# A change to a kernel

A Trainium2 kernel in raw Bass. Each change is traced through the code before it is run; then its result is given, and at the end why.

## The inputs

The reference program's inputs, by name, type and shape:

~~~text
x: float32 [128, 64, 128]
ctx_1024: float32 [128, 64, 128]
mask_Bx1xSxS2_ik1: int32 [128, 1, 64, 64]
L0_attn_Wq: float32 [128, 128]
L0_attn_Wk: float32 [128, 128]
L0_attn_Wv: float32 [128, 128]
L0_attn_Wo: float32 [128, 128]
L0_attn_rel_emb: float32 [511, 8]
L0_ffn_Wr: float32 [128, 8]
L0_ffn_br: float32 [8]
L0_ffn_W1: float32 [8, 128, 256]
L0_ffn_b1: float32 [8, 256]
L0_ffn_W2: float32 [8, 256, 256]
L0_ffn_b2: float32 [8, 256]
L0_ffn_W3: float32 [8, 256, 128]
L0_ffn_b3: float32 [8, 128]
L1_attn_W_omega: float32 [128, 128]
L1_attn_b_omega: float32 [128]
L1_attn_log_scale: float32 [128]
L1_attn_ln_gamma: float32 [512]
L1_attn_ln_beta: float32 [512]
L1_attn_W1: float32 [256, 512]
L1_attn_b1: float32 [256]
L1_attn_W2: float32 [128, 256]
L1_attn_b2: float32 [128]
L1_xattn_wq: float32 [128, 128]
L1_xattn_wk: float32 [128, 128]
L1_xattn_wv: float32 [128, 128]
L1_xattn_wo: float32 [128, 128]
L1_xattn_bo: float32 [128]
L1_ffn_w_router: float32 [128]
L1_ffn_W1: float32 [128, 512]
L1_ffn_b1: float32 [512]
L1_ffn_W2: float32 [512, 128]
L1_ffn_b2: float32 [128]
~~~

## The kernel

This version passes the check below. Parts that the changes do not touch are left out, as marked.

~~~python
import numpy as np
import concourse.bass as bass
from concourse import mybir
from contextlib import ExitStack
F32 = mybir.dt.float32
BF16 = mybir.dt.bfloat16
I32 = mybir.dt.int32
U32 = mybir.dt.uint32
ALU = mybir.AluOpType
ACT = mybir.ActivationFunctionType
AX = mybir.AxisListType
BATCH, SEQ, D = 128, 64, 128
# ... lines 13 to 15 left out
PARTS = 128
TILES = BATCH * SEQ // PARTS
PER_CHUNK = 4
CHUNKS = TILES // PER_CHUNK
CTOK = PER_CHUNK * PARTS
CSEQ = 2 * PER_CHUNK
SCORES = PAIRS * 2 * SEQ
EXPERTS, HID = 8, 256
WAVES, WTILES, GROUP, RING = 4, TILES // 4, 2, 4
PERIOD = GROUP * RING
BLOCKS = -(-((2 * WTILES * PARTS + EXPERTS * (PARTS - 1)) // PARTS) // PERIOD) * PERIOD
FF = 512
VCOL = DH + 1
QUADS = HEADS // 4
# ... lines 30 to 41 left out
def constants():
# ... lines 43 to 50 left out
    for b in range(2):
        rows = slice(SEQ * b, SEQ * b + SEQ)
# ... lines 53 to 64 left out
def need(eng, sem, count):
    if isinstance(count, int) and count <= 0:
        return
    eng.wait_ge(sem, count)
def inside(n, count):
    return not isinstance(n, int) or 0 <= n < count
def sweep(eng, count, lead, lag, step, period=2, split=False):
    first = -(-(lag + 2) // period) * period
    rounds = (count - lead - first) // period
    call = step if split else lambda k, ph, r, base: step(k, ph)
    for k in range(-lead, first):
        call(k, k % period, 0, k)
    with eng.Fori(0, rounds) as r:
        for u in range(period):
            call(r * period + (first + u), u, r, first + u)
    for k in range(first + period * rounds, count + lag):
        call(k, k % period, 0, k)
# ... lines 82 to 85 left out
class Mem:
# ... lines 87 to 92 left out
        for sem in self.old:
            self.nc.release_semaphore(sem)
    def clear_old(self, engine):
        nums = sorted(sem.num for sem in self.old)
        for n in nums:
            if n - 1 not in nums:
                end = next(e for e in range(n + 1, 257) if e not in nums)
                engine.sem_clear(range(n, end))
    def sb(self, name, shape, dt=F32):
        return self.stack.enter_context(self.nc.sbuf_tensor(f"{self.tag}_{name}", list(shape), dt))
    def ps(self, name, shape, dt=F32):
        return self.stack.enter_context(self.nc.psum_tensor(f"{self.tag}_{name}", list(shape), dt))
    def sem(self, name):
        self.g.sems.append(self.nc.alloc_semaphore(f"{self.tag}_{name}"))
        return self.g.sems[-1]
def bc(ap, *shape):
    return ap.to_broadcast(list(shape))
def moments(v, dve, g, half, sq, var, s_v, s_var, part=slice(0, TILES), done=0):
    even, odd, mean = g.stat[:, part, 1], g.stat[:, part, 4], g.mean[:, part]
    half, sq, var = half[:, part], sq[:, part], var[:, part]
    v.tensor_tensor(mean, even, odd, ALU.add).then_inc(s_v, 1)
    v.tensor_tensor(half, even, odd, ALU.subtract).then_inc(s_v, 1)
    v.tensor_tensor(var, g.stat[:, part, 2], g.stat[:, part, 5], ALU.add).then_inc(s_v, 1)
    dve.wait_ge(s_v, done + 3)
    v.tensor_scalar(mean, mean, 0.5, None, ALU.mult).then_inc(s_v, 1)
    v.tensor_tensor(sq, half, half, ALU.mult).then_inc(s_v, 1)
    v.tensor_scalar(var, var, 1.0 / D, LN_EPS, ALU.mult, ALU.add).then_inc(s_v, 1)
    dve.wait_ge(s_v, done + 6)
# ... lines 121 to 126 stand in the diff
        per = TILES // pieces
        half, sq, var = (m.sb(n, [PARTS, TILES]) for n in ("half", "sq", "var"))
        w = m.sb("w", [PARTS, D])
        xn = m.sb("xn", [PARTS, 3, CTOK])
        p_t, p_q = (m.ps(n, [PARTS, 2, CTOK]) for n in ("p_t", "p_q"))
        s_const, s_w, s_stat, s_set = (m.sem(n) for n in (
# ... lines 133 to 140 stand in the diff
                m.clear_old(sp)
                for q in range(pieces):
                    sp.dma_start(g.x[:, q * per:(q + 1) * per, :],
                                 io["x"][:, q * per:(q + 1) * per, :]).then_inc(s_x[q], 16)
                    if q == 0:
# ... lines 146 to 163 stand in the diff
                v = nc.vector
                def stats(p):
                    for t in range(*parts[p]):
                        if t % per == 0:
                            dve.wait_ge(s_x[t // per], 16)
                        v.bn_stats(g.stat[:, t, :], g.x[:, t, :]).then_inc(s_stat, 1)
                def variance(p):
                    dve.wait_ge(s_stat, parts[p][1])
                    moments(v, dve, g, half, sq, var, s_v, s_var, slice(*parts[p]), 6 * p)
                def inverse(p):
# ... lines 174 to 207 stand in the diff
            @block.scalar
            def _(act):
                def root(p):
# ... lines 211 to 241 stand in the diff
                                                       xn[:, n % 3, u * D:(u + 1) * D],
                                                       g.const[:, C_ID:C_ID + 128])
                        last.then_inc(s_tr, 1)
                turn(0)
                pe.wait_ge(s_w, 16)
                for n in range(CHUNKS):
                    turn(n + 1)
                    pe.wait_ge(s_src, n + 1)
                    need(pe, s_qt, n - 1)
                    nc.tensor.matmul(p_q[:, n % 2, :], w[:], g.kt[:, n * CTOK:(n + 1) * CTOK],
                                     start=True, stop=True).then_inc(s_proj, 1)
def norm_block(nc, g, tag, loads=()):
    with ExitStack() as stack:
# ... lines 255 to 259 left out
        with nc.Block() as block:
# ... lines 261 to 266 left out
            def _(dve):
# ... lines 268 to 270 left out
                v.reciprocal(g.rstd[:], half[:]).then_inc(s_v, 1)
# ... lines 272 to 275 left out
def turned_rows(io, first):
    rows = io["ctx_t"].rearrange("(r n) t -> n r t", r=QUADS)
    return rows[:, :, bass.ds(first, CTOK)]
class Ahead:
    def __init__(self, nc, m):
        self.w = m.sb("w", [PARTS, 3, D])
        self.ctx = m.sb("ctx", [PARTS, 4, CTOK])
        self.s_w = nc.alloc_semaphore("ahead_weights_in")
# ... lines 284 to 306 left out
def context_block(nc, g, io):
    LEAD = 2
    with ExitStack() as stack:
# ... lines 310 to 312 left out
        xn, src = m.sb("xn", [PARTS, 2, CTOK]), m.sb("src", [PARTS, 2, CTOK])
        p_t, p_q, p_k, p_v = (m.ps(n, [PARTS, 2, CTOK]) for n in ("p_t", "p_q", "p_k", "p_v"))
        s_v, s_var, s_root, s_rstd = (m.sem(n) for n in ("vector_step", "variance", "root", "rstd_ready"))
        s_xn, s_tr, s_src, s_q, s_k, s_val, s_qk, s_kk, s_vk, s_ones = (m.sem(n) for n in (
            "xn_ready", "transposed", "src_ready", "queries_done", "keys_done", "values_done",
            "queries_kept", "keys_kept", "values_kept", "ones_set"))
        with nc.Block() as block:
# ... lines 320 to 335 left out
            def _(dve):
# ... lines 337 to 342 left out
                def normed(n):
                    if n < CHUNKS:
                        need(dve, s_tr, n - 1)
                        for u in range(PER_CHUNK):
                            t = n * PER_CHUNK + u
                            v.tensor_scalar(xn[:, n % 2, u * D:(u + 1) * D], g.x[:, t, :],
                                            g.mean[:, t:t + 1], g.rstd[:, t:t + 1],
                                            ALU.subtract, ALU.mult).then_inc(s_xn, 1)
                moments(v, dve, g, half, sq, var, s_v, s_var)
                dve.wait_ge(s_root, 1)
                v.reciprocal(g.rstd[:], half[:]).then_inc(s_rstd, 1)
                dve.wait_ge(s_rstd, 1)
# ... lines 355 to 362 left out
            def _(act):
# ... lines 364 to 369 left out
                def source(n):
                    if n < CHUNKS:
                        act.wait_ge(s_tr, n + 1)
                        need(act, s_q, n - 1)
                        nc.scalar.copy(src[:, n % 2, :], p_t[:, n % 2, :]).then_inc(s_src, 1)
# ... lines 375 to 377 left out
                for k in range(CHUNKS):
                    source(k + 1)
                    act.wait_ge(s_q, k + 1)
                    nc.scalar.copy(g.qt[:, k * CTOK:(k + 1) * CTOK], p_q[:, k % 2, :]).then_inc(s_qk, 1)
                    keys(k + LEAD)
            @block.tensor
            def _(pe):
# ... lines 385 to 395 left out
                def turn(n):
                    if n < CHUNKS:
                        pe.wait_ge(s_xn, PER_CHUNK * (n + 1))
# ... lines 399 to 403 left out
                        last.then_inc(s_tr, 1)
# ... lines 405 to 407 left out
                for k in range(CHUNKS):
                    turn(k + 1)
                    pe.wait_ge(s_src, k + 1)
# ... lines 411 to 414 left out
def bias_block(nc, g, io):
    with ExitStack() as stack:
        m = Mem(nc, stack, "bias", g)
        GROUP = 4
        GROUPS = SEQ // GROUP
# ... lines 420 to 425 left out
        s_w, s_kv, s_kept, s_turned = (m.sem(n) for n in (
# ... lines 427 to 433 left out
        with nc.Block() as block:
# ... lines 435 to 464 left out
            def _(pe):
                for h in range(PAIRS):
                    pe.wait_ge(s_rel[h % 2], 16 * (h // 2 + 1))
                    for q in range(GROUPS):
# ... lines 469 to 478 left out
                        if q % 8 == 3:
# ... lines 480 to 485 left out
                            rows = g.kt[:, n * CTOK:(n + 1) * CTOK]
# ... lines 487 to 494 left out
            def _(act):
                def pair(h):
                    for q in range(0, GROUPS, 2):
# ... lines 498 to 501 left out
                        if q % 8 == 6:
                            n = 2 * h + q // 8
                            act.wait_ge(s_kv, n + 1)
                            nc.scalar.copy(g.kt[:, bass.ts(n, CTOK)], p_k[:, q // 8, :]).then_inc(s_kept, 1)
                repeat(act, PAIRS, pair)
            @block.vector
            def _(dve):
                def pair(h):
                    for q in range(1, GROUPS, 2):
# ... lines 511 to 514 left out
                        if q % 8 == 5:
                            n = 2 * h + q // 8
                            dve.wait_ge(s_kv, n + 1)
                            nc.vector.transpose(
                                g.v2[:, bass.ts(n, CSEQ), :, :, 0:DH].rearrange("p b h r d -> p (b h) r d"),
                                p_v[:, q // 8, :]).then_inc(s_turned, 1)
                for h in range(PAIRS):
                    pair(h)
def core_block(nc, g, io, tag, wo=None, bo=None, bias=False, mask=None, ahead=False, project=False):
    with ExitStack() as stack:
        m = Mem(nc, stack, tag, g)
        SLOTS, RING, PERIOD, MASKS = 3, 6, 12, 3
# ... lines 527 to 536 left out
        outs = 1 if wo or project else 2
# ... lines 538 to 553 left out
            bow = m.sb("bo", [PARTS, D])
        if project:
            half, sq, var = (m.sb(n, [PARTS, TILES]) for n in ("half", "sq", "var"))
            xn = m.sb("xn", [PARTS, 3, CTOK])
# ... lines 558 to 565 stand in the diff
            s_lead = [m.sem(f"leading_bias_in{n}") for n in range(2)]
            s_banks, s_laid = m.sem("banks_written"), m.sem("bias_laid")
            def score_bank(slot, half):
                return p_s[:, slot, half, :].rearrange("p (b h n c) -> p h n b c", b=2, h=2, c=SEQ // 2)
# ... lines 570 to 577 left out
        GROUPS = TILES // 2
        adjusts = 1 if bias else 0
        extra = 16
        with nc.Block() as block:
            @block.sync
            def _(sp):
# ... lines 584 to 590 left out
                def masks(n, place):
                    need(sp, s_shut, n - MASKS + 1)
                    for jh in range(HALVES):
                        sp.dma_start(mt[:, place, jh, :, :], mask_rows(io[mask], jh, n)
                                     ).then_inc(s_mask[place], 16)
                def group(n, ph):
# ... lines 597 to 615 left out
                    if inside(n, GROUPS):
# ... lines 617 to 621 left out
                        for hh in range(4):
                            rows = slice(32 * hh, 32 * hh + 32)
# ... lines 624 to 626 left out
                if not ahead:
                    sweep(sp, GROUPS, 6 if project else 0, 1, group, 6)
                    if project:
                        sp.wait_ge(g.s_cleared, 16 * WAVES)
                    return
                for k in range(GROUPS + 1):
# ... lines 633 to 637 left out
                    if done > 0 and done % 4 == 0:
                        sp.wait_ge(s_kst, 4 * done)
                        part = slice((done - 4) * 4 * SEQ, done * 4 * SEQ)
                        sp.dma_start(g.kt[:, part], io["ctx_t"][:, part]).then_inc(g.s_ahead, 16)
                sp.wait_ge(s_kst, 4 * GROUPS)
                part = slice((GROUPS - 4) * 4 * SEQ, GROUPS * 4 * SEQ)
                sp.dma_start(g.kt[:, part], io["ctx_t"][:, part]).then_inc(g.s_ahead, 16)
            @block.gpsimd
            def _(pool):
# ... lines 647 to 660 stand in the diff
                    n, par = k + 1, (ph + 1) % 2
                    if inside(n, TILES):
                        need(pool, s_top2, n + 1)
                        need(pool, s_shift, n - 1)
                        nc.gpsimd.tensor_tensor(
                            spread[:, par, :, :],
                            bc(top2[:, par, :].rearrange("p (n o) -> p n o", o=1), PARTS, 16, 32),
                            bc(g.delta[:].rearrange("p (o c) -> p o c", o=1), PARTS, 16, 32),
                            ALU.mult).then_inc(s_spread, 1)
                    if bo and ph % 4 == 0 and inside(k, TILES):
                        xt = g.x[:, bass.ds(k, 4), :]
                        nc.gpsimd.tensor_tensor(
                            xt, xt, bc(bow[:].rearrange("p (o d) -> p o d", o=1), PARTS, 4, D),
                            ALU.add).then_inc(s_bo, 4)
                    n = k - 2
                    if not wo and inside(n, TILES):
                        xt = g.x[:, bass.ds(n, 1), :].rearrange("p o d -> p (o d)")
# ... lines 678 to 686 stand in the diff
                else:
                    sweep(pool, TILES, 1, 2, step, PERIOD)
            @block.vector
            def _(dve):
                v = nc.vector
                if mask:
                    v.tensor_copy(ident16[:], g.const[:, C_ID:C_ID + 128]).then_inc(s_id, 1)
                last_lag = 8 if wo else 4
                if project:
                    moments(v, dve, g, half, sq, var, s_v, s_var)
# ... lines 697 to 702 stand in the diff
                        place = (ph + 6) // 4 % 3
                        need(dve, s_ctx[place], 16 * (r + (base + 6) // PERIOD))
                        v.transpose(
                            g.v2[:, bass.ds(c * 2, CSEQ), :, :, 0:DH].rearrange("p b h r d -> p (b h) d r"),
                            g.turned[:, place, :]).then_inc(s_turned, 2)
                    n = k + 4
                    if mask and ph % 2 == 0 and inside(n, TILES):
                        gs = ((ph + 4) // 2) % 2
                        place = ((ph + 4) // 2) % MASKS
                        rounds = r * (PERIOD // 6) + (base + 4 - 2 * place) // 6
                        need(dve, s_mask[place], rounds * 32 + 32)
                        need(dve, s_sc, n - 2)
                        v.tensor_scalar(shut[:, gs, :, :, :], mt[:, place, :, :, :], 0, SHUT,
# ... lines 716 to 718 left out
                    if inside(n, TILES):
                        need(dve, s_sc, n + 1)
                        if bias and sub == 0:
                            need(dve, s_extra[gs], (n - 2 * gs) * (extra // 4) + extra)
                        if bias:
# ... lines 724 to 750 left out
                    if wo and ph % 4 == 3 and inside(done, TILES):
                        xt = g.x[:, bass.ds(done, 4), :].rearrange("p t d -> p (t d)")
# ... lines 753 to 756 left out
                    if inside(n, TILES):
                        need(dve, s_rs, n + 1)
                        need(dve, s_ot if wo else s_x, n - RING + 1)
                        v.tensor_tensor(
                            on[:, (ph - 1) % RING, :].rearrange("p (h d) -> p h d", d=DH),
# ... lines 762 to 785 stand in the diff
                        nc.scalar.activation(
                            prob[:, par, :, :, :, :, :].rearrange("p g b h r i -> p (g b h r i)"),
                            p_s[:, ph % SLOTS, :, :].rearrange("p g c -> p (g c)"),
                            ACT.Exp, scale=SM_SCALE).then_inc(s_prob, 1)
                    n = k + SLOTS
                    if bias and inside(n, TILES):
                        gs = ((ph + SLOTS) // 2) % 2
                        if isinstance(k, int) and k < 0:
# ... lines 794 to 799 left out
                    if par == 0 and inside(n, TILES):
                        need(act, s_sc, n - 2)
                        for hh in range(4):
                            nc.scalar.activation(
                                kst[:, ((ph + 4) // 2) % 2, :, :, 32 * hh:32 * hh + 32],
                                g.kt[:, bass.ds(n * 2 * SEQ, 4 * SEQ)].rearrange(
                                    "p (b h j) -> p b h j", h=2, j=32),
                                ACT.Identity, scale=g.const[:, C_HEAD + hh:C_HEAD + hh + 1]
                                ).then_inc(s_kst, 1)
                    n = k + 3
                    if par == 1 and inside(n, TILES):
                        need(act, s_sc, n - 2)
                        if project:
                            need(act, s_src, n - (ph + 3) % 4 + 4)
                        for c in range(2):
                            nc.scalar.activation(
                                qm[:, ((ph + 3) // 2) % 2, :, c * SEQ:c * SEQ + SEQ],
                                g.qt[:, bass.ds(n * 2 * SEQ, 4 * SEQ)].rearrange(
                                    "p (b i) -> p b i", i=SEQ),
                                ACT.Identity, scale=g.const[:, C_QUAD + c:C_QUAD + c + 1]
                                ).then_inc(s_q, 1)
                    n = k - 5
                    if wo and ph % 4 == 1 and inside(n, TILES):
# ... lines 823 to 833 stand in the diff
                if bias:
                    for slot in range(SLOTS):
                        last = mm(p_s[:, slot, 0, :].rearrange("p (r c) -> p r c", r=4), g.neg[:],
                                  bc(g.neg[:].rearrange("p (o c) -> p o c", o=1), PARTS, 4, PARTS),
# ... lines 838 to 841 left out
                if not project:
# ... lines 843 to 845 left out
                def step(k, ph):
                    if inside(k, TILES):
                        par, slot = ph % 2, ph % SLOTS
                        need(pe, s_spread, k + 1)
                        for half in range(HALVES):
                            last = mm(p_s[:, slot, half, :].rearrange(
                                          "p (b h c) -> p b h c", b=2, h=2), g.neg[:],
                                      bc(spread[:, par, 8 * half:8 * half + 8, :].rearrange(
# ... lines 854 to 858 left out
                    if inside(n, TILES):
# ... lines 860 to 877 left out
                        for b in range(2):
                            for jh in range(HALVES):
                                at = (2 * b + jh) * 2 * SEQ
                                for half in range(HALVES):
                                    rows = slice(64 * half, 64 * half + 64)
# ... lines 883 to 919 left out
                            last = mm(p_y[:, u * D:u * D + D], ot[:, u * D:u * D + D], w[:],
                                      start=u == 0, stop=True, skip_group_check=True)
                        last.then_inc(s_y, 4)
                    c = k + 7
# ... lines 924 to 929 stand in the diff
                                                       xn[:, place, u * D:(u + 1) * D],
                                                       g.const[:, C_ID:C_ID + 128])
                        last.then_inc(s_tr, 4)
                sweep(pe, TILES, 7 if project else 2, 6, step, PERIOD)
def norm_chunk(nc, g, xn, n, sem):
    for u in range(PER_CHUNK):
        t = n * PER_CHUNK + u
        nc.vector.tensor_scalar(xn[:, u * D:(u + 1) * D], g.x[:, t, :], g.mean[:, bass.ts(t, 1)],
                                g.rstd[:, bass.ts(t, 1)], ALU.subtract, ALU.mult).then_inc(sem, 1)
def fetch_wait(pool, g, w):
    for n in range(RING):
        pool.wait_ge(g.s_st[n], 16 * ((w + 1) * BLOCKS // PERIOD))
def fetch(nc, g, w, tiles):
    for t in tiles:
        for j in range(2):
            nc.gpsimd.indirect_dma_start(
                g.yg[:, w % 2, t, j, :], None, g.ys_dram[w],
                bass.IndirectOffsetOnAxis(ap=g.index[:, w, j, t:t + 1], axis=0)
                ).then_inc(g.s_back[w][t // PER_CHUNK], 16)
def combine(nc, dve, g, s_acc, s_stat, w, q, first=0):
    v = nc.vector
    dve.wait_ge(g.s_back[w][q], 16 * 2 * PER_CHUNK)
    for j in range(2):
# ... lines 953 to 958 left out
        dve.wait_ge(s_acc, 2 * ((w - first) * PER_CHUNK + q) + j + 1)
# ... lines 960 to 978 left out
def prepare(nc, dve, g, s_memory, s_rate, s_prep, s_w1g, s_wsums, p_b, p_m, p_c):
# ... lines 980 to 1000 left out
    for f in range(4):
        v.tensor_tensor(a.w1g[:, f, :], a.w1g[:, f, :], a.wmean[:], ALU.subtract).then_inc(s_prep, 1)
def owners(nc, owner, base, count, engine):
    _, values = nc.values_load_multi_w_load_instructions(
        owner[0:1, bass.ds(base, count)], engines=(engine,), min_val=0, max_val=EXPERTS - 1,
        skip_runtime_bounds_check_because="a count of at most 8, cut to 7 where it is made")
    return values
def experts_block(nc, g, io):
    WCHUNKS = WTILES // PER_CHUNK
    with ExitStack() as stack:
# ... lines 1011 to 1015 left out
        lean = m.sb("lean", [PARTS, TILES])
        xn = m.sb("xn", [PARTS, WAVES, WTILES, D])
# ... lines 1018 to 1023 left out
        best, best2, first = (m.sb(n, [PARTS, WTILES]) for n in ("best", "best2", "first"))
        gap = m.sb("gap", [PARTS, WAVES, WTILES])
        tot, run, place = (m.sb(n, [PARTS, EXPERTS, WTILES]) for n in ("tot", "run", "place"))
# ... lines 1027 to 1045 left out
        s_b, s_b12, s_b12k, s_lean, s_merged, s_mkept = (m.sem(n) for n in (
# ... lines 1047 to 1050 left out
        s_v, s_var, s_root, s_rstd = (m.sem(n) for n in ("vector_step", "variance", "root", "rstd_ready"))
        s_xn, s_xn_too, s_tr, s_xt, s_lg, s_r, s_gap, s_hot, s_share, s_pre, s_index = (m.sem(n) for n in (
# ... lines 1053 to 1064 left out
        with nc.Block() as block:
            @block.sync
            def _(sp):
# ... lines 1068 to 1074 left out
                def load(i):
# ... lines 1076 to 1079 left out
                    rows = g.xs_dram[w][q * GROUP * PARTS:(q + 1) * GROUP * PARTS, :]
                    sp.dma_start(xb[:, i % RING, :, :], rows.rearrange("(b p) d -> p b d", p=PARTS)
                                 ).then_inc(s_ld[i % RING], 16)
                def store(i):
                    w, q = i // groups, i % groups
                    sp.wait_ge(s_e, GROUP * (i + 1))
                    rows = g.ys_dram[w][q * GROUP * PARTS:(q + 1) * GROUP * PARTS, :]
# ... lines 1087 to 1096 left out
            def _(pool):
                pool.wait_ge(g.s_cleared, 16 * WAVES)
                def dispatch(w):
                    pool.wait_ge(s_xn, WTILES // 2 * (w + 1))
                    pool.wait_ge(s_xn_too, WTILES // 2 * (w + 1))
                    pool.wait_ge(s_index, w + 1)
                    for t in range(WTILES):
                        for j in range(2):
                            nc.gpsimd.indirect_dma_start(
                                g.xs_dram[w], bass.IndirectOffsetOnAxis(ap=index[:, w, j, t:t + 1], axis=0),
                                xn[:, w, t, :], None).then_inc(s_out[w], 16)
# ... lines 1108 to 1116 left out
            def _(pe):
                mm = nc.tensor.matmul
                def turn(w, c):
                    i = w * WCHUNKS + c
                    pe.wait_ge(s_xn, 2 * (i + 1))
                    pe.wait_ge(s_xn_too, 2 * (i + 1))
# ... lines 1123 to 1126 left out
                    last.then_inc(s_tr, 1)
# ... lines 1128 to 1229 left out
            def _(act):
                def normed(w, c):
                    for u in range(PER_CHUNK // 2):
                        t = w * WTILES + c * PER_CHUNK + u
                        nc.scalar.activation(xn[:, w, c * PER_CHUNK + u, :], g.x[:, t, :], ACT.Identity,
                                             bias=lean[:, t:t + 1], scale=g.rstd[:, t:t + 1]
                                             ).then_inc(s_xn, 1)
                def keep(w, c):
                    act.wait_ge(s_tr, w * WCHUNKS + c + 1)
# ... lines 1239 to 1261 left out
                act.wait_ge(s_lean, 1)
# ... lines 1263 to 1292 left out
            def _(dve):
                v = nc.vector
                v.scalar_tensor_tensor(lean[:], g.mean[:], -1.0, g.rstd[:], ALU.mult, ALU.mult
                                       ).then_inc(s_lean, 1)
# ... lines 1297 to 1304 left out
                def normed(w):
                    for c in range(WCHUNKS):
                        for u in range(PER_CHUNK // 2, PER_CHUNK):
                            t = c * PER_CHUNK + u
                            at = w * WTILES + t
                            v.tensor_scalar(xn[:, w, t, :], g.x[:, at, :], g.mean[:, at:at + 1],
                                            g.rstd[:, at:at + 1], ALU.subtract, ALU.mult
                                            ).then_inc(s_xn_too, 1)
                def choose(w):
# ... lines 1314 to 1327 left out
                    v.tensor_tensor(gap[:, w, :], best2[:], best[:], ALU.subtract).then_inc(s_gap, 1)
# ... lines 1329 to 1366 left out
                def rows(base, u, e):
# ... lines 1368 to 1429 left out
                part = slice(0, 2 * WTILES)
                moments(v, dve, g, half, sq, var, s_v, s_var, part)
                dve.wait_ge(s_root, 1)
                v.reciprocal(g.rstd[:, part], half[:, part]).then_inc(s_rstd, 1)
                dve.wait_ge(s_rstd, 1)
                v.scalar_tensor_tensor(g.offset[:, part], g.mean[:, part], -1.0, g.rstd[:, part],
                                       ALU.mult, ALU.mult).then_inc(s_rstd, 1)
# ... lines 1437 to 1439 left out
def memory_block(nc, g, io):
    with ExitStack() as stack:
# ... lines 1442 to 1447 left out
        xn = m.sb("xn", [PARTS, 4, CTOK])
        summed = m.sb("summed", [PARTS, 2, CTOK])
        turns, whole, part, size = (m.sb(n, [PARTS, CTOK]) for n in (
# ... lines 1451 to 1466 left out
        S = {n: m.sem(n) for n in (
            "quarter", "added", "rows_stat", "row_step", "row_var", "row_root", "row_rstd",
            "offset", "xn", "summed",
            "sum_kept", "phi", "turns", "whole", "part", "wave", "cm", "mem", "prod", "ret",
            "bn", "var_step", "var", "root", "rinv", "diag", "turned", "turn_kept", "mixed",
            "hidden", "gelu", "out", "plus", "xs", "x", "stats")}
# ... lines 1473 to 1481 left out
        with nc.Block() as block:
# ... lines 1483 to 1551 left out
            def _(act):
# ... lines 1553 to 1558 left out
                for k in STEPS:
# ... lines 1560 to 1571 left out
                    if inside(n, CHUNKS):
                        need(act, S["part"], n + 1)
                        need(act, S["prod"], 2 * (n - 1))
                        A(sin[:, n % 2, :], part[:], ACT.Sin, scale=-TURN).then_inc(S["wave"], 1)
                        A(size[:], part[:], ACT.Abs).then_inc(S["wave"], 1)
# ... lines 1577 to 1587 left out
                    if inside(n, CHUNKS):
# ... lines 1589 to 1593 left out
                        for u in range(PER_CHUNK):
                            t = n * PER_CHUNK + u
                            A(xn[:, n % 4, u * D:(u + 1) * D], g.x[:, t, :], ACT.Identity,
                              scale=g.rstd[:, t:t + 1], bias=offset[:, t:t + 1]).then_inc(S["xn"], 1)
# ... lines 1598 to 1631 left out
            def _(dve):
                v = nc.vector
                for k in STEPS:
                    n = k + 1
                    if inside(n, CHUNKS):
# ... lines 1637 to 1646 left out
                        v.tensor_tensor(c[:, :, 3, :], by_tile(by_cos[:, 1, :]),
                                        by_tile(by_sin[:, 0, :]), ALU.subtract).then_inc(S["ret"], 1)
                    q = k + 2
                    if inside(q, CHUNKS):
# ... lines 1651 to 1658 left out
                        v.scalar_tensor_tensor(part[:], whole[:], MAGIC, turns[:],
                                               ALU.subtract, ALU.subtract).then_inc(S["part"], 1)
# ... lines 1661 to 1699 left out
                    if k in SETTLED:
# ... lines 1701 to 1703 left out
                        v.reciprocal(g.rstd[:, span], mean_half[:, span]).then_inc(S["row_rstd"], 1)
# ... lines 1705 to 1707 left out
                    if inside(j, CHUNKS):
                        need(dve, S["x"], j + 1)
                        for u in range(PER_CHUNK):
                            t = j * PER_CHUNK + u
                            v.bn_stats(g.stat[:, t, :], g.x[:, t, :]).then_inc(S["stats"], 1)
# ... lines 1713 to 1720 left out
def depths_block(nc, g, io, out):
    with ExitStack() as stack:
# ... lines 1723 to 1726 left out
        xn = m.sb("xn", [PARTS, TILES, D])
# ... lines 1728 to 1733 left out
        rows = m.sb("rows", [PARTS, SEQ])
# ... lines 1735 to 1741 left out
        S = {n: m.sem(n) for n in (
            "order_in", "scales", "xn", "dot", "score", "transposed",
            "xt", "hidden", "gelu", "out", "kept", "twice", "rows_done", "rows", "sig", "step",
            "weights", "turned", "weight", "res", "stored")}
        ROWS_AT, TURN_AT, TWICE_AT = 5, 9, 5
        tiles = lambda k: slice(k * PER_CHUNK, (k + 1) * PER_CHUNK)
        with nc.Block() as block:
# ... lines 1749 to 1757 left out
            def _(pe):
                mm = nc.tensor.matmul
                pe.wait_ge(g.depths.s_in, 16 * len(g.depths.loads))
                def turn(n):
                    pe.wait_ge(S["xn"], PER_CHUNK * (n + 1))
# ... lines 1763 to 1805 left out
            def _(act):
# ... lines 1807 to 1813 left out
                for k in range(CHUNKS):
# ... lines 1815 to 1817 left out
                    for f in range(NF):
                        act.wait_ge(S["hidden"], k * NF + f + 1)
                        A(gel[:, k % 2, f, :], p_h[:, f, :], ACT.Gelu_apprx_tanh,
                          bias=b1[:, f:f + 1]).then_inc(S["gelu"], 1)
                    if k == ROWS_AT:
                        act.wait_ge(S["rows"], 1)
                        A(sig[:], rows[:], ACT.Sigmoid).then_inc(S["sig"], 1)
                    for c in (2 * (k - TWICE_AT), 2 * (k - TWICE_AT) + 1):
                        if inside(c, CHUNKS):
                            act.wait_ge(S["scales"], 2)
                            act.wait_ge(S["dot"], TILES)
                            act.wait_ge(S["xn"], PER_CHUNK * (c + 1))
                            for u in range(PER_CHUNK):
                                t = c * PER_CHUNK + u
                                last = A(g.x[:, t, :], g.x[:, t, :], ACT.Identity,
                                         scale=raised[:, t:t + 1], bias=offset[:, t:t + 1])
                            last.then_inc(S["twice"], 1)
            @block.vector
            def _(dve):
                v = nc.vector
                def normed(k):
                    for t in range(k * PER_CHUNK, (k + 1) * PER_CHUNK):
                        v.tensor_scalar(xn[:, t, :], g.x[:, t, :], g.mean[:, t:t + 1],
                                        g.rstd[:, t:t + 1], ALU.subtract, ALU.mult
                                        ).then_inc(S["xn"], 1)
# ... lines 1843 to 1863 left out
                v.tensor_scalar(raised[:], g.rstd[:], 1.0, None, ALU.add).then_inc(S["scales"], 1)
# ... lines 1865 to 1880 left out
                v.tensor_copy(rows[:], p_r[:, 0:SEQ]).then_inc(S["rows"], 1)
# ... lines 1882 to 1884 left out
                v.tensor_tensor(ahead[:], others, own, ALU.is_gt).then_inc(S["step"], 1)
                kept(4)
                v.tensor_tensor(same[:], others, own, ALU.is_equal).then_inc(S["step"], 1)
# ... lines 1888 to 1890 left out
                v.tensor_tensor(same[:], same[:], tri[:], ALU.mult).then_inc(S["step"], 1)
                dve.wait_ge(S["step"], 3)
                v.tensor_tensor(ahead[:], ahead[:], same[:], ALU.add).then_inc(S["step"], 1)
                dve.wait_ge(S["step"], 4)
                kept(6)
                v.tensor_reduce(rank[:], ahead[:], AX.X, ALU.add).then_inc(S["step"], 1)
# ... lines 1897 to 1915 left out
def program(nc, io, out, stages=99):
    with ExitStack() as stack:
# ... lines 1918 to 1925 left out
        g.mean, g.rstd = m.sb("mean", [PARTS, TILES]), m.sb("rstd", [PARTS, TILES])
        g.xs_dram = [nc.dram_tensor(f"rows_to_experts{n}", (BLOCKS * PARTS, D), F32).ap() for n in range(WAVES)]
        g.ys_dram = [nc.dram_tensor(f"rows_of_experts{n}", (BLOCKS * PARTS, D), F32).ap()
                     for n in range(WAVES)]
        g.zero = m.sb("zero", [PARTS, D])
        g.s_cleared = nc.alloc_semaphore("rows_cleared")
        with ExitStack() as attention:
            a = Mem(nc, attention, "attn")
            g.qt, g.kt = a.sb("qt", [PARTS, BATCH * SEQ]), a.sb("kt", [PARTS, BATCH * SEQ])
# ... lines 1935 to 1937 left out
                g.qi = Mem(nc, places, "place").sb("qi", [PARTS, SEQ, BATCH])
# ... lines 1939 to 1979 left out
                g.qt, g.kt = a.sb("qt", [PARTS, BATCH * SEQ]), a.sb("kt", [PARTS, BATCH * SEQ])
# ... lines 1981 to 2040 left out
def kernel(**inputs):
# ... lines 2042 to 2045 left out
    io = {k: nc.dram_tensor(f"in_{k}", v.shape, mybir.dt.from_np(v.dtype), kind="ExternalInput").ap()
# ... lines 2047 to 2052 left out
~~~

## The check

Each version is built for the chip and then run in the instruction-level simulator with its race detector on. The run must end, and the outputs must be finite and agree with the reference within bounds. A version can fail by a data race, a semaphore race, a deadlock, NaN or inf, wrong values, a read of memory that it has not written, or a refusal by the build. The simulator fills memory that was never written with NaN and refuses most reads of bytes that still belong to an earlier tile.

## Change 1, to the kernel above

~~~diff
--- before.py
+++ after.py
@@ -121,6 +121,7 @@
     v.scalar_tensor_tensor(var, sq, 0.25, var, ALU.mult, ALU.add).then_inc(s_var, 1)
 def start_block(nc, g, io, wq):
     parts = ((0, 8), (8, 16), (16, 32), (32, 48), (48, 64))
+    part_of = [p for p, (first, end) in enumerate(parts) for _ in range(first, end, PER_CHUNK)]
     with ExitStack() as stack:
         m = Mem(nc, stack, "start", g)
         pieces = 8
@@ -133,8 +134,11 @@
             "constants_in", "weights_in", "stats_done", "constants_set"))
         s_x = [m.sem(f"x_in{n}") for n in range(pieces)]
         s_v, s_var, s_root, s_rstd = (m.sem(n) for n in ("vector_step", "variance", "root", "rstd_ready"))
-        s_xn, s_tr, s_src, s_proj, s_qt, s_qi = (m.sem(n) for n in (
-            "xn_ready", "transposed", "source_kept", "queries_done", "queries_kept", "queries_by_place"))
+        s_xn, s_xn_act, s_xn_pool = (m.sem(n) for n in ("xn_ready", "xn_third", "xn_fourth"))
+        s_tr, s_src, s_proj, s_qt, s_qi = (m.sem(n) for n in (
+            "transposed", "source_kept", "queries_done", "queries_kept", "queries_by_place"))
+        lean = m.sb("lean", [PARTS, TILES])
+        s_lean = m.sem("lean_ready")
         with nc.Block() as block:
             @block.sync
             def _(sp):
@@ -146,18 +150,32 @@
                         sp.dma_start(g.const[:], io["const"]).then_inc(s_const, 16)
                     if q == 1:
                         sp.dma_start(w[:], io[wq]).then_inc(s_w, 16)
+                sp.wait_ge(s_set, 1)
+                for rows in g.xs_dram[:2]:
+                    sp.dma_start(
+                        rows.rearrange("(p r) d -> p r d", p=PARTS),
+                        bc(g.zero[:].rearrange("p (o d) -> p o d", o=1), PARTS, BLOCKS, D)
+                        ).then_inc(g.s_cleared, 16)
             @block.gpsimd
             def _(pool):
                 nc.gpsimd.memset(g.zero[:], 0.0).then_inc(s_set, 1)
-                for p, (first, end) in enumerate(parts):
-                    pool.wait_ge(s_rstd, p + 1)
-                    for n in range(first // PER_CHUNK, end // PER_CHUNK):
+                def normed(n):
+                    if n < CHUNKS:
+                        pool.wait_ge(s_rstd, part_of[n] + 1)
                         need(pool, s_tr, n - 2)
-                        for u in range(PER_CHUNK):
-                            t = n * PER_CHUNK + u
-                            nc.gpsimd.tensor_scalar(
-                                xn[:, n % 3, u * D:(u + 1) * D], g.x[:, t, :], g.mean[:, t:t + 1],
-                                g.rstd[:, t:t + 1], ALU.subtract, ALU.mult).then_inc(s_xn, 1)
+                        t = n * PER_CHUNK + 3
+                        nc.gpsimd.tensor_scalar(
+                            xn[:, n % 3, 3 * D:], g.x[:, t, :], g.mean[:, t:t + 1],
+                            g.rstd[:, t:t + 1], ALU.subtract, ALU.mult).then_inc(s_xn_pool, 1)
+                normed(0)
+                normed(1)
+                for n in range(CHUNKS):
+                    normed(n + 2)
+                    pool.wait_ge(s_qt, n + 1)
+                    nc.gpsimd.tensor_copy(
+                        g.qi[:, :, n * CSEQ:(n + 1) * CSEQ].rearrange("p i b -> p b i"),
+                        g.qt[:, n * CTOK:(n + 1) * CTOK].rearrange("p (b i) -> p b i", i=SEQ)
+                        ).then_inc(s_qi, 1)
                 nc.gpsimd.memset(g.v2[:, :, :, :, DH], 1.0).then_inc(s_set, 1)
             @block.vector
             def _(dve):
@@ -174,34 +192,38 @@
                     part = slice(*parts[p])
                     dve.wait_ge(s_root, p + 1)
                     v.reciprocal(g.rstd[:, part], half[:, part]).then_inc(s_rstd, 1)
-                def by_place(first, end):
+                    dve.wait_ge(s_rstd, p + 1)
+                    v.scalar_tensor_tensor(lean[:, part], g.mean[:, part], -1.0, g.rstd[:, part],
+                                           ALU.mult, ALU.mult).then_inc(s_lean, 1)
+                def normed(first, end):
                     for n in range(first, end):
-                        dve.wait_ge(s_qt, n + 1)
-                        v.tensor_copy(
-                            g.qi[:, :, n * CSEQ:(n + 1) * CSEQ].rearrange("p i b -> p b i"),
-                            g.qt[:, n * CTOK:(n + 1) * CTOK].rearrange("p (b i) -> p b i", i=SEQ)
-                            ).then_inc(s_qi, 1)
+                        need(dve, s_tr, n - 2)
+                        for u in range(2):
+                            t = n * PER_CHUNK + u
+                            v.tensor_scalar(xn[:, n % 3, u * D:(u + 1) * D], g.x[:, t, :], g.mean[:, t:t + 1],
+                                            g.rstd[:, t:t + 1], ALU.subtract, ALU.mult).then_inc(s_xn, 1)
                 stats(0)
                 variance(0)
                 stats(1)
                 inverse(0)
+                normed(0, 2)
                 variance(1)
                 stats(2)
                 inverse(1)
+                normed(2, 4)
                 variance(2)
-                by_place(0, 1)
+                stats(3)
                 inverse(2)
-                by_place(1, 2)
-                stats(3)
-                by_place(2, 3)
+                normed(4, 6)
                 variance(3)
-                by_place(3, 6)
+                normed(6, 8)
+                stats(4)
                 inverse(3)
-                stats(4)
+                normed(8, 10)
                 variance(4)
-                by_place(6, 10)
+                normed(10, 12)
                 inverse(4)
-                by_place(10, CHUNKS)
+                normed(12, CHUNKS)
                 dve.wait_ge(s_const, 16)
                 v.tensor_copy(g.neg[:], g.const[:, C_NEG:C_NEG + 128]).then_inc(s_set, 1)
                 v.tensor_copy(g.delta[:], g.const[:, C_DELTA:C_DELTA + 32]).then_inc(s_set, 1)
@@ -211,31 +233,44 @@
                     part = slice(*parts[p])
                     act.wait_ge(s_var, p + 1)
                     nc.scalar.activation(half[:, part], var[:, part], ACT.Sqrt).then_inc(s_root, 1)
+                def normed(n):
+                    if n < CHUNKS:
+                        act.wait_ge(s_lean, part_of[n] + 1)
+                        need(act, s_tr, n - 2)
+                        t = n * PER_CHUNK + 2
+                        nc.scalar.activation(xn[:, n % 3, 2 * D:3 * D], g.x[:, t, :], ACT.Identity,
+                                             bias=lean[:, t:t + 1], scale=g.rstd[:, t:t + 1]
+                                             ).then_inc(s_xn_act, 1)
                 def source(n):
                     if n < CHUNKS:
                         act.wait_ge(s_tr, n + 1)
                         nc.scalar.copy(g.kt[:, n * CTOK:(n + 1) * CTOK], p_t[:, n % 2, :]).then_inc(s_src, 1)
                 def queries(first, end):
                     for n in range(first, end):
+                        normed(n + 2)
                         source(n + 1)
                         act.wait_ge(s_proj, n + 1)
                         nc.scalar.copy(g.qt[:, n * CTOK:(n + 1) * CTOK], p_q[:, n % 2, :]).then_inc(s_qt, 1)
                 root(0)
+                normed(0)
+                normed(1)
                 root(1)
                 source(0)
-                queries(0, 2)
+                queries(0, 1)
                 root(2)
-                queries(2, 6)
+                queries(1, 4)
                 root(3)
-                queries(6, 10)
+                queries(4, 8)
                 root(4)
-                queries(10, CHUNKS)
+                queries(8, CHUNKS)
             @block.tensor
             def _(pe):
                 pe.wait_ge(s_const, 16)
                 def turn(n):
                     if n < CHUNKS:
-                        pe.wait_ge(s_xn, PER_CHUNK * (n + 1))
+                        pe.wait_ge(s_xn, 2 * (n + 1))
+                        pe.wait_ge(s_xn_act, n + 1)
+                        pe.wait_ge(s_xn_pool, n + 1)
                         need(pe, s_src, n - 1)
                         for u in range(PER_CHUNK):
                             last = nc.tensor.transpose(p_t[:, n % 2, u * D:(u + 1) * D],
@@ -558,8 +593,8 @@
             p_t = m.ps("p_t", [PARTS, CTOK])
             s_v, s_var, s_root, s_rstd = (m.sem(n) for n in (
                 "vector_step", "variance", "root", "rstd_ready"))
-            s_xn, s_tr, s_src, s_turned = (m.sem(n) for n in (
-                "xn_ready", "transposed", "source_kept", "values_turned"))
+            s_xn, s_xn_too, s_tr, s_src, s_turned = (m.sem(n) for n in (
+                "xn_ready", "xn_odd_ready", "transposed", "source_kept", "values_turned"))
             s_ctx = [m.sem(f"context_in{n}") for n in range(3)]
         if bias:
             bt = m.sb("bt", [PARTS, HALVES, 2, PAIRS, 4, SEQ // 2])
@@ -647,14 +682,11 @@
                 nc.gpsimd.memset(vb[:], 0.0).then_inc(s_zero, 1)
                 if bo:
                     pool.wait_ge(s_w, 32)
-                def normed(c, place):
-                    need(pool, s_tr, c - 8)
-                    for u in range(PER_CHUNK):
-                        nc.gpsimd.tensor_scalar(
-                            xn[:, place, u * D:(u + 1) * D],
-                            g.x[:, bass.ds(c + u, 1), :].rearrange("p o d -> p (o d)"),
-                            g.mean[:, bass.ds(c + u, 1)], g.rstd[:, bass.ds(c + u, 1)],
-                            ALU.subtract, ALU.mult).then_inc(s_xn, 1)
+                def normed(n):
+                    need(pool, s_tr, n - n % 4 - 8)
+                    nc.gpsimd.tensor_scalar(
+                        xn[:, n // 4 % 3, n % 4 * D:(n % 4 + 1) * D], g.x[:, n, :], g.mean[:, n:n + 1],
+                        g.rstd[:, n:n + 1], ALU.subtract, ALU.mult).then_inc(s_xn, 2)
                 if project:
                     pool.wait_ge(s_rstd, 1)
                 def step(k, ph):
@@ -678,9 +710,8 @@
                         need(pool, s_on, n + 1)
                         nc.gpsimd.tensor_tensor(xt, xt, on[:, (ph - 2) % RING, :],
                                                 ALU.add).then_inc(s_x, 1)
-                    c = k + 10
-                    if project and ph % 4 == 2 and inside(c, TILES):
-                        normed(c, (ph + 10) // 4 % 3)
+                    if project and ph % 2 == 0 and inside(k + 10, TILES):
+                        normed(k + 10)
                 if project:
                     for k in range(-10, TILES + 2):
                         step(k, k % PERIOD)
@@ -697,6 +728,11 @@
                     dve.wait_ge(s_root, 1)
                     v.reciprocal(g.rstd[:], half[:]).then_inc(s_rstd, 1)
                     dve.wait_ge(g.s_ahead, 16 * AHEAD)
+                def normed(n):
+                    need(dve, s_tr, n - n % 4 - 8)
+                    v.tensor_scalar(
+                        xn[:, n // 4 % 3, n % 4 * D:(n % 4 + 1) * D], g.x[:, n, :], g.mean[:, n:n + 1],
+                        g.rstd[:, n:n + 1], ALU.subtract, ALU.mult).then_inc(s_xn_too, 2)
                 def step(k, ph, r, base):
                     c = k + 6
                     if project and ph % 4 == 2 and inside(c, TILES):
@@ -762,24 +798,29 @@
                             o[:, :, 0:DH],
                             bc(rsum[:, par, :].rearrange("p (h o) -> p h o", o=1), PARTS, HEADS, DH),
                             ALU.mult).then_inc(s_on, 1)
+                    if project and ph % 2 == 1 and inside(k + 10, TILES):
+                        normed(k + 10)
                 if project:
-                    for k in range(-6, TILES + last_lag):
+                    for k in range(-10, TILES + last_lag):
                         step(k, k % PERIOD, 0, k)
                 else:
                     sweep(dve, TILES, 4, last_lag, step, PERIOD, split=True)
             @block.scalar
             def _(act):
+                def clear(w):
+                    nc.scalar.dma_start(
+                        g.xs_dram[w].rearrange("(p r) d -> p r d", p=PARTS),
+                        bc(g.zero[:].rearrange("p (o d) -> p o d", o=1), PARTS, BLOCKS, D)
+                        ).then_inc(g.s_cleared, 16)
                 if project:
-                    for rows in g.xs_dram:
-                        nc.scalar.dma_start(
-                            rows.rearrange("(p r) d -> p r d", p=PARTS),
-                            bc(g.zero[:].rearrange("p (o d) -> p o d", o=1), PARTS, BLOCKS, D)
-                            ).then_inc(g.s_cleared, 16)
+                    clear(2)
                     act.wait_ge(s_var, 1)
                     nc.scalar.activation(half[:], var[:], ACT.Sqrt).then_inc(s_root, 1)
                     act.wait_ge(g.s_ahead, 16 * AHEAD)
                 def step(k, ph):
                     par = ph % 2
+                    if project and isinstance(k, int) and k == 9:
+                        clear(3)
                     if inside(k, TILES):
                         need(act, s_shift, k + 1)
                         need(act, s_av, k - 1)
@@ -823,11 +864,11 @@
                         need(act, s_ot, n + 4)
                         need(act, s_y, n)
                         nc.scalar.copy(ot[:], p_y[:]).then_inc(s_otk, 4)
-                    c = k + 5
-                    if project and ph % 4 == 3 and inside(c, TILES):
+                    c = k + 4
+                    if project and ph % 4 == 0 and inside(c, TILES):
                         need(act, s_tr, c + 4)
                         nc.scalar.copy(g.qt[:, bass.ds(c * D, CTOK)], p_t[:]).then_inc(s_src, 4)
-                sweep(act, TILES, 5 if project else 4, 5, step, PERIOD)
+                sweep(act, TILES, 4, 5, step, PERIOD)
             @block.tensor
             def _(pe):
                 mm = nc.tensor.matmul
@@ -924,6 +965,7 @@
                     if project and ph % 4 == 1 and inside(c, TILES):
                         place = (ph + 7) // 4 % 3
                         need(pe, s_xn, c + 4)
+                        need(pe, s_xn_too, c + 4)
                         need(pe, s_src, c)
                         for u in range(PER_CHUNK):
                             last = nc.tensor.transpose(p_t[:, u * D:(u + 1) * D],
~~~

### Trace

1. Hunks in diff order.
   - `start_block` gains `part_of`, the semaphores `s_xn_act`, `s_xn_pool`, `s_lean`, and the buffer `lean` (64 fp32, 256 bytes per partition).
   - The sync engine waits `s_set` at 1, then clears `g.xs_dram[:2]` from `g.zero`.
   - GpSimd normalises the fourth tile of each chunk and takes over the `g.qt` to `g.qi` copy.
   - VectorE drops `by_place`, computes `lean`, and normalises tiles 0 and 1 of each chunk.
   - ScalarE normalises tile 2, and the order of `root` and `queries` changes.
   - The PE's `turn` waits on three semaphores for `xn`.
   - `core_block` gains `s_xn_too`. GpSimd normalises even tiles (`s_xn` +2) and VectorE odd tiles (`s_xn_too` +2).
   - The VectorE loop starts at -10. ScalarE clears waves 2 and 3, and its `p_t` copy moves from k+5 to k+4 with lead 4. The PE waits on both counts.

2. `part_of`: the parts hold 2, 2, 4, 4 and 4 chunks, so the list has 16 entries. Chunk 4 maps to part 2, chunk 8 to part 3, chunk 12 to part 4. Every `part_of[n]` is guarded by `n < CHUNKS`.

3. Is `sp.wait_ge(s_set, 1)` met only by the memset of `g.zero`? The printed increments are that memset, the later `g.v2` memset, and VectorE's `g.neg` and `g.delta` copies. The copies follow `normed(12, CHUNKS)`, whose chunk 15 waits `s_tr` 13. That needs `s_xn_pool` 13, from GpSimd instructions queued after the zero memset. The second memset is on the same queue. So the first increment comes first by causality, and the wait closes on the intended writer, given that one queue's increments arrive in order.

4. `xn` in the start block has three slots. Chunk n replaces chunk n-3, and each of the three writers has a `need(..., s_tr, n - 2)`, meaning transposes 0 to n-3 are done. The column ranges 0:2D, 2D:3D and 3D: are disjoint. The PE counts 2(n+1), n+1 and n+1 agree with two VectorE, one ScalarE and one GpSimd increment per chunk. All operands are fp32 in SBUF, so GpSimd touches no PSUM.

5. Statistics in the start block: `moments` waits on `s_v` after the mean's second write. `inverse` issues the reciprocal, then `dve.wait_ge(s_rstd, p + 1)` before `lean` and before VectorE's `normed`. ScalarE waits `s_lean`, and GpSimd waits `s_rstd`. This read after write on VectorE is covered by that wait.

6. Can the start block deadlock?
   - First trip: `root(0)` lets `inverse(0)` and `normed(0, 2)` run. ScalarE and GpSimd supply chunks 0 and 1, the PE turns 0 and 1, and `source(0)` permits projection 0.
   - `queries(0, 1)` needs `s_lean` 2, whose `root(1)` is already issued.
   - Middle: ScalarE's n=2 calls `normed(4)` and needs `s_lean` 3, with `root(2)` issued. VectorE reaches `inverse(2)` after chunk 3, which needs only `s_tr` 1.
   - ScalarE's n=6 calls `normed(8)` and needs `s_lean` 4, with `root(3)` issued. VectorE's chunk 7 needs `s_tr` 5, and transpose 4 needs `source(2)`, earlier.
   - Late: n=10 calls `normed(12)` after `root(4)`. VectorE's chunk 11 needs `s_tr` 9, available from the turn of chunk 8.
   - GpSimd's copy n waits `s_qt` n+1 after it has supplied chunk n+2, which keeps the PE's `turn(n + 1)` ahead. No cycle appears.

7. `g.s_cleared`: the sync engine adds 32, `clear(2)` 16 and `clear(3)` 16, giving 64 = `16 * WAVES`. The readers wait for the whole sum, so sharing between queues is harmless. ScalarE's `sweep` has first = 12, so k = 9 is an integer step met once.

8. Counts in the core block: for a chunk starting at c, GpSimd has handled tiles c and c+2 and earlier evens, giving `s_xn` = c+4. The odd side gives `s_xn_too` = c+4. At k=-10 GpSimd handles tile 0, at k=-9 VectorE tile 1, and at k=53 VectorE tile 63. Slot `n // 4 % 3` agrees with the PE's `(ph + 7) // 4 % 3`. Replacing chunk c-12 needs `s_tr` c-8, which is `n - n % 4 - 8`.

9. Does VectorE's read of an odd `g.x` tile race with GpSimd's addition into `xt`? GpSimd updates tile n after `need(pool, s_on, n + 1)`. VectorE makes that increment in its step n+1, eleven steps after its `normed(n)` at step n-10, on a FIFO engine. The write after the read is ordered.

10. ScalarE's `p_t` copy of chunk c now runs at k = c-4, with c = 0 at k = -4 (ph 8). The first `qm` use is at k = c-3, after `need(act, s_src, ...)`. The PE turns the chunk at its k = c-7, and chunk c+4 at k = c-3 waits `s_src` c+4. Those waits still close.

11. What orders VectorE's new read of `g.rstd` in the core block? The lines are:
   `v.reciprocal(g.rstd[:], half[:]).then_inc(s_rstd, 1)`
   `dve.wait_ge(g.s_ahead, 16 * AHEAD)`
   and then the loop from k = -10. At k = -10 the parity is even, so no `normed`. The printed stages have c = -4, n = -6 and others negative, all shut by `inside`. At k = -9, `normed(1)` runs: `need(dve, s_tr, 1 - 1 - 8)` is -8 and returns at once. The instruction reads `g.rstd[:, 1:2]` as a per-partition scalar.

12. Could the `g.s_ahead` wait cover it? That semaphore's printed increments are the sync engine's DMAs into `g.kt` in the `ahead` core block. None depends on this reciprocal. The wait on `s_rstd` belongs to GpSimd only, `pool.wait_ge(s_rstd, 1)`. VectorE's first `normed` to wait on `s_tr` at all is n = 13 (value 4), long after n = 1. Before the change VectorE did not read `g.rstd` in this block's printed lines, so no wait was needed there.

13. Does program order on VectorE suffice? The Trainium skill's VectorE page says the pipeline drain does not make a same-engine read after write safe. It reports precisely a [P,1] statistic read as the next operation's scalar coming back stale, and names a semaphore as a cure. Here no engine instruction is printed between the reciprocal and the first `normed`. The left-out lines of `step` lie among stages gated by `inside`. The start and context blocks both have `dve.wait_ge(s_rstd, ...)` at this point. The access is unordered.

14. Weighing: the start block's rotation, the counts and the clears close. The unordered `g.rstd` read in the projecting core block is certain on every schedule for a detector that requires a semaphore between a VectorE write and its read. Stale values could follow from it, but the race is met first. The `s_set` wait is a lesser risk, closed by causality. The forecast is a data race on `g.rstd`.

Verdict before the run: it fails with a data race (chance of passing: 8 in 100).

### Result

The version failed with a data race.

~~~text
RaceCondition: Single-core race (core 0)
READ(g_rstd) without proper synchronization with prior op WRITE(g_rstd) which is DVE instruction #631, but this READ is only synchronized with DVE instructions through #630.
Prior Instruction I-5573 : DVE Reciprocal wait:S[core1_root]>=1 out=[dt.float32@g_rstd_set:[[64, 128], [1, 64]]] in=[dt.float32@core1_half_set:[[64, 128], [1, 64]]]  update:S[core1_rstd_ready]++1
Current Instruction I-5575 : DVE TensorScalarPtr out=[dt.float32@core1_xn_set+128:[[1536, 128], [1, 128]]] in=[dt.float32@g_x_set+128:[[8192, 128], [1, 128]], dt.float32@g_mean_set+1:[[64, 128], [1, 1]], dt.float32@g_rstd_set+1:[[64, 128], [1, 1]]] op0=AluOpType.subtract reverse0=False op1=AluOpType.mult reverse1=False apply_transpose=False is_tensor_scalar_addr=False is_scalar_tensor_tensor=False is_tensor_tensor_scan=False negate_second_output=False  update:S[core1_xn_odd_ready]+=2
~~~

## Trying a fix

Steps 11 to 13 found this fault. Instruction #631, I-5573, is the reciprocal into `g.rstd` that raises `core1_rstd_ready`; I-5575 is VectorE's `normed(1)`, reading `g_rstd_set+1` while synchronised only through #630. VectorE needs its own wait on `s_rstd`, placed once before the loop.

~~~diff
--- before.py
+++ after.py
@@ -728,4 +728,5 @@
                     dve.wait_ge(s_root, 1)
                     v.reciprocal(g.rstd[:], half[:]).then_inc(s_rstd, 1)
+                    dve.wait_ge(s_rstd, 1)
                     dve.wait_ge(g.s_ahead, 16 * AHEAD)
                 def normed(n):
~~~

The reciprocal raises `s_rstd` to 1 on completion, and the added wait stands after it and before every `normed` of the block, so each read of `g.rstd` is ordered. The wait needs only an instruction already issued, so it adds no cycle. `g.mean` is covered by the waits in `moments`. The remaining risk is a second fault hidden by the first, in the moved `p_t` copy, the `xn` slots or the split clears, whose printed counts close. Chance of passing: 82 in 100.

The patched version passed the check.

The patched version passed, and the check reported no second fault behind the race; it was not run on a chip. The added `dve.wait_ge(s_rstd, 1)` cures the fault: it orders VectorE's reads of `g.rstd` in this block after the reciprocal. It waits once, before the loop, and keeps every part of the change. The printed lines show no other place to mend: the start and context blocks already wait on `s_rstd`.

## Why change 1 failed

The deciding rule is in the Trainium skill's VectorE page: program order and the drain do not make a read after write on that engine safe. Before the change GpSimd was the printed reader of `g.rstd` in this block, protected by `pool.wait_ge(s_rstd, 1)`.

A chip could be harmed, though this was not run; how long the `g.s_ahead` wait would delay the read is unknown.

The trace in hindsight. Steps 11 to 13 decided it, and they hold: the absent `s_rstd` wait, the guard value for tile 1, and the VectorE rule. The recounts agree: the first odd tile with a positive guard is 13, with value 4; the clears total 32 + 16 + 16 = 64; `s_xn` and `s_xn_too` reach c+4.

The patched version keeps everything else, so under the simulator its pass settles the doubts on the start-block cycle (step 6), the split clears (step 7), and the `xn`, `g.x` and `p_t` order (steps 8 to 10). The lesser risk named in step 14, the `s_set` wait of step 3, stands in the patched version and raised no error. Steps 11 and 13 rested partly on left-out lines of `step`.

To carry over. When work moves to another engine, carry over each wait that protected its inputs on the old engine, unless a wait, an explicit drain or a draining barrier already on the new engine's path orders the same access. This includes a wait on a value that VectorE itself has just written, since VectorE program order does not cover a read after write.
